# A change to a kernel

A Trainium2 kernel in raw Bass for eight cores. Each change is traced through the code before it is run; then its result is given, and at the end why.

## The inputs

From the reference program:

~~~python
kernel_name = 'mk_adj_preln_d1_adj_r2_ec2c25'
_drawn_inputs = setup_inputs
def setup_inputs(seed: int=0):
    np.random.seed(seed)
    _w = jnp.asarray
    def _rec_inputs():
        import jax
        import jax.numpy as jnp
        _gk = jax.random.key(seed)
        x = 7.22e-05 + 1 * jax.random.normal(jax.random.fold_in(_gk, 1), (32, 256, 1024), jnp.float32)
        _w = (1.0 + jnp.arange(256, dtype=jnp.float32)) ** (-0.5)
        _w = _w / _w.mean()
        _pij = jnp.clip(0.03125 * _w[:, None] * _w[None, :], 0.0, 1.0)
        _a = jax.random.uniform(jax.random.fold_in(_gk, 2), (256, 256)) < _pij
        _a = jnp.logical_or(_a, jnp.swapaxes(_a, -1, -2))
        _a = jnp.logical_or(_a, jnp.eye(256, dtype=bool))
        _af = _a.astype(jnp.float32)
        _af = _af * jax.random.uniform(jax.random.fold_in(_gk, 3), (256, 256), jnp.float32, 0.05, 0.0885215)
        adj = _af
        return (x, adj)
    x, adj = _rec_inputs()
    def _L0_gnn_setup():
        import jax, jax.numpy as jnp
        import numpy as np
        B, S, N = (8, 256, 1024)
        HID = 256
        K = 8
        def _construct_adj(x, k):
            Bn, Sn, Nn = x.shape
            fv = x.mean(axis=1)
            nf = fv / jnp.linalg.norm(fv, axis=1, keepdims=True)
            sim = nf[:, :, None] * nf[:, None, :]
            kk = min(k, Nn - 1)
            _, idx = jax.lax.top_k(sim, kk + 1)
            idx = idx[..., 1:]
            b_ix = jnp.arange(Bn)[:, None, None]
            r_ix = jnp.arange(Nn)[None, :, None]
            adj = jnp.zeros((Bn, Nn, Nn), x.dtype).at[b_ix, r_ix, idx].set(1.0)
            adj = jnp.maximum(adj, jnp.swapaxes(adj, 1, 2))
            d = jnp.arange(Nn)
            adj = adj.at[:, d, d].set(1.0)
            return adj
        def _gc(x, adj, W, b):
            deg = adj.sum(axis=2, keepdims=True)
            deg = jnp.where(deg == 0, jnp.ones_like(deg), deg)
            h = x @ W.T + b
            return jnp.einsum('bij,bjh->bih', adj / deg, h)
        key = jax.random.key(seed)
        k0, k1, k2 = jax.random.split(key, 3)
        x = jax.random.normal(k0, (B, S, N), jnp.float32)
        W1 = jax.random.normal(k1, (HID, S), jnp.float32) * 0.02
        b1 = jnp.zeros((HID,), jnp.float32)
        W2 = jax.random.normal(k2, (S, HID), jnp.float32) * 0.02
        b2 = jnp.zeros((S,), jnp.float32)
        return {'x': x, 'W1': W1, 'b1': b1, 'W2': W2, 'b2': b2}
    _L0_gnn_all = _L0_gnn_setup()
    _L0_gnn_in = {k: v for k, v in _L0_gnn_all.items() if k in ('b1', 'b2')}
    del _L0_gnn_all
    return {'x': x, 'adj': adj, 'L0_gnn_b1': _L0_gnn_in['b1'], 'L0_gnn_b2': _L0_gnn_in['b2']}
def setup_inputs(seed=0):
    import zlib
    import numpy as np
    out = dict(_drawn_inputs(seed))
    spreads = {'L0_gnn_b1': (0.0, 0.403), 'L0_gnn_b2': (0.0, 0.1)}
    factors = {}
    for name, (base, spread) in spreads.items():
        noise = np.random.default_rng([zlib.crc32(name.encode()), seed]).standard_normal(out[name].shape)
        drawn = base * np.exp(spread * noise) if base else spread * noise
        out[name] = jnp.asarray(drawn.astype(out[name].dtype))
    for name, factor in factors.items():
        out[name] = (out[name] * factor).astype(out[name].dtype)
    return out
~~~

## The kernel

This version passes the check below. Parts that the changes do not touch are left out, as marked.

~~~python
import concourse.bass as bass
from concourse import mybir
from contextlib import ExitStack
CORES = 8
def adjacency_gnn_kernel(nc, x, adj, b1, b2, out):
    F32 = mybir.dt.float32
    F16 = mybir.dt.float16
    U32 = mybir.dt.uint32
    I32 = mybir.dt.int32
    ALU = mybir.AluOpType
    ACT = mybir.ActivationFunctionType
    AX = mybir.AxisListType
    B, S, N = x.shape
    P = 128
    KT = S // P
    HALF = 512
    NH = N // HALF
    T = 8
    DEG = float(T + 1)
    HS = 1024.0
    EPS = 1e-5
    TINY = 2.0 ** -60
    RING = 3
    TILES = tuple((n, k) for n in range(B) for k in range(KT))
    TURN = {tile: t for t, tile in enumerate(TILES)}
    LAST = TILES[-1]
    NORM_ON_POOL = TILES[2:4]
    NORM_ON_DVE = tuple(tile for tile in TILES if tile not in NORM_ON_POOL)
    QUAD = 32
    NQ = P // QUAD
    QW = N // NQ
    FILLER = -2.0
    ctx = ExitStack()
    with ctx:
        def sb(name, shape, dt=F32):
            return ctx.enter_context(nc.sbuf_tensor(name, shape, dt))
        def sem(name):
            return ctx.enter_context(nc.semaphore(name))
        def sem_per_tile(name, first=0):
            return [[sem(f"{name}{n}_{k}") for k in range(KT)] if n >= first else None for n in range(B)]
        x_sb = sb("x_sb", [P, B, KT, N])
        h_f32 = sb("h_f32", [P, B, KT, N])
        h_split = sb("h_split", [P, B, 2, KT, N], F16)
        g_f32 = sb("g_f32", [P, B, KT, N])
        g_split = sb("g_split", [P, B, 2, KT, N], F16)
        result = h_f32
        adj_sb = sb("adj_sb", [P, KT, S])
        w_scaled = sb("w_scaled", [P, KT, S])
        w_raw = sb("w_raw", [P, KT, S])
        w_t32 = sb("w_t32", [P, KT, S])
# ... lines 51 to 56 stand in the diff
        rows_used = sb("rows_used", [P, 1])
        bound_row = sb("bound_row", [1, 4])
        eps_t = sb("eps_t", [P, 1])
        bias_rows = sb("bias_rows", [2 * KT, P])
        bias_t = sb("bias_t", [P, 2 * KT])
        b1_t, b2_t = bias_t[:, 0:KT], bias_t[:, KT:2 * KT]
        setup = sb("setup", [P, 8, KT])
        ROWMAX, CPOW, CINV, WSC, BABS, BND, BOUND, LARGEST = range(8)
        sc1 = sb("sc1", [P, KT, 2])
# ... lines 66 to 70 left out
        meanvar = sb("meanvar", [P, B, KT, 2])
        std = sb("std", [P, B, KT])
        nrm = sb("nrm", [P, B, 4, KT])
# ... lines 74 to 88 left out
        h_sum = sb("h_sum", [P, KT, B])
# ... lines 90 to 98 left out
        ps_ring = [ctx.enter_context(nc.psum_tensor(f"ps_ring{r}", [P, NH, HALF], F32)) for r in range(RING)]
        ps_cs = ctx.enter_context(nc.psum_tensor("ps_cs", [P, HALF], F32))
# ... lines 101 to 111 left out
        s_bound_max = sem("layer1_bound_of_all_rows")
        s_bound_all = sem("layer1_bound_on_all_partitions")
        s_large = sem("layer1_bound_copied")
        s_bias_rows = sem("biases_transposed")
        s_bias_t = sem("biases_copied")
        s_b1abs = sem("bias1_magnitude")
        s_cleared = sem("constants_cleared")
        s_ident = sem("identity_ready")
        s_ichain = sem("dve_identity_chain")
# ... lines 121 to 127 stand in the diff
        s_wscale = sem("w_scale_ready")
        s_scales = sem("scales_ready")
        s_wscaled = sem("w_scaled_ready")
        s_whi = sem("w_hi_ready")
        s_chain = sem("dve_chain")
        s_nchain = sem("dve_norm_chain")
        s_wchain = sem("dve_setup_chain")
        s_pchain = sem("pool_chain")
        s_var = sem("var_ready")
        s_std = sem("std_ready")
        s_norm = sem("norm_ready")
# ... lines 139 to 141 left out
        s_h = sem_per_tile("h_ready")
        s_hhi = sem_per_tile("h_hi_ready", 2)
        s_hlo = sem_per_tile("h_lo_ready", 2)
        s_cs = sem("colsum_done")
        s_csread = sem("colsum_read")
        s_csmax = sem("quarters_best_found")
        s_rank = sem("hubs_ranked")
        s_hubs = [sem(f"hub_products_gathered{n}") for n in range(B)]
        s_sums = sem("sums_through_layer1")
        s_hubsum = sem("hub_sum_ready")
        s_bias1 = [sem(f"bias1_ready{n}") for n in range(B)]
        s_q8 = sem("q8_ready")
        s_excess = [sem(f"hub_excess_ready{n}") for n in range(B)]
# ... lines 155 to 162 stand in the diff
        s_hubset = [sem(f"hub_columns_set{n}") for n in range(B)]
        s_gemm2 = sem("gemm2_done")
        s_xb = sem_per_tile("x_with_bias2_")
        s_o = sem_per_tile("out_ready")
        s_stored = sem("stored")
        s_flag = sem("flag_ready")
        s_flagrows = sem("flag_rows_ready")
        s_flagall = sem("flag_of_all_rows_ready")
# ... lines 171 to 180 left out
        any_x, any_h, any_g = x_sb[:, 0], x_sb[:, 1], x_sb[:, 2]
        any_y = x_sb[:, 3].rearrange("p k n -> p (k n)").rearrange("p (j s) -> p j s", j=NT)
        any_adj = h_f32[:, 0:4].rearrange("p a k n -> p (a k) n")
# ... lines 184 to 193 left out
        def any_bank(e):
            return ps_ring[e % BANKS // NH][:, e % NH, :]
# ... lines 196 to 206 left out
        PE_ORDER = (("warm_early", 8), ("warm", 10), ("weights_raw",), ("bias",), ("warm", 5),
# ... lines 208 to 216 left out
        UNITS = [(step[0].split("_")[0],) + step[1:] for step in PE_ORDER
                 if step[0] in ("gemm1_k0", "gemm2")]
        UNIT_OF = {step[:3]: step[3] for step in UNITS}
        GEMM1_ORDER = [step[1:3] for step in PE_ORDER if step[0] == "gemm1_k1"]
        GEMM2_ORDER = [step[1:3] for step in PE_ORDER if step[0] == "gemm2"]
        def unit(kind, n, m):
            return ps_ring[UNIT_OF[kind, n, m]]
# ... lines 224 to 229 left out
        def pieces_done(n, m):
            return sum(len(pieces(*tile)) for tile in GEMM2_ORDER[:GEMM2_ORDER.index((n, m))])
        SPARE = UNIT_OF["gemm2", B - 2, KT - 1]
        def in_colsum_bank(n, m, cols):
            return (n, m) == GEMM2_ORDER[0] and cols.start == 0
        def place(n, m, cols):
            if in_colsum_bank(n, m, cols):
                return ps_cs[:, cols]
            if cols.stop - cols.start < HALF and cols.stop == N:
                return ps_ring[SPARE][:, 0, 0:cols.stop - cols.start]
            start = cols.start % HALF
            return unit("gemm2", n, m)[:, cols.start // HALF, start:start + cols.stop - cols.start]
        PRODUCT1_F32 = (0, 1)
        HI_ON_ACT = (3,)
        PRODUCT2_F32 = (0,)
# ... lines 245 to 250 stand in the diff
            eng.wait_ge(s_rank, 1)
            regs = [eng.alloc_register(f"hub{n}_{t}") for t in range(T)]
            eng.load(regs, rank_idx[n:n + 1, 0:T])
            return [eng.snap(r, min_val=0, max_val=N - 1) for r in regs]
        def gather(eng, copy, columns, n):
            for m in range(KT):
                eng.wait_ge(s_aside[n][m], 1)
            for t, v in enumerate(columns):
                ins = copy(hub_p[:, n, :, t:t + 1], g_f32[:, n, :, bass.ds(v, 1)])
            ins.then_inc(s_hubs[n], 1)
        block = ctx.enter_context(nc.Block())
        @block.sync
        def _(sp):
            def load(n, k):
                sp.dma_start(x_sb[:, n, k, :], x[n, k * P:(k + 1) * P, :]).then_inc(x_in[n][k][0], 16)
            n, k = TILES[0]
            for hf in range(NH):
                cols = slice(hf * HALF, (hf + 1) * HALF)
                sp.dma_start(x_sb[:, n, k, cols], x[n, k * P:(k + 1) * P, cols]).then_inc(x_in[n][k][hf], 16)
            sp.dma_start(adj_sb[:, :, :], adj.rearrange("(m p) s -> p m s", p=P)).then_inc(in_adj, 16)
            for tile in TILES[1:]:
# ... lines 272 to 286 left out
                for k in range(KT):
                    sp.dma_start(any_x[:, k], x[n, k * P:(k + 1) * P, :]).then_inc(a_x, 16)
                sp.wait_ge(a_dve, ITEMS * n + ITEMS)
                for k in range(KT):
                    sp.dma_start(out[n, k * P:(k + 1) * P, :], any_out[:, k]).then_inc(a_stored, 16)
                sp.wait_ge(a_stored, 16 * KT * (n + 1))
            when_flagged(sp, any_sp, flag)
            sp.wait_ge(s_stored, 16 * stores)
        @block.gpsimd
# ... lines 296 to 306 stand in the diff
            pool.memset(best32[:, T * NQ:], FILLER).then_inc(s_fvset, 1)
            steps = [0]
            def link(ins):
# ... lines 310 to 315 stand in the diff
                pool.wait_ge(s_var, TURN[n, k] + 1)
                pool.wait_ge(s_inverse, NORM_ON_POOL.index((n, k)) + 1)
                link(pool.tensor_scalar(t1, meanvar[:, n, k, 1:2], EPS, y, ALU.add, ALU.mult))
                link(pool.tensor_scalar(t2, t1, y, -0.5 * HS ** -2, ALU.mult, ALU.mult))
                link(pool.tensor_scalar(scale, t2, 1.5, y, ALU.add, ALU.mult))
                pool.tensor_scalar(nmr[:, n, k:k + 1], meanvar[:, n, k, 0:1], scale, -1.0, ALU.mult, ALU.mult
                                   ).then_inc(s_norm_pool, 1)
            def w_split():
                pool.wait_ge(w_ready, 1)
# ... lines 325 to 328 left out
            def bound():
                pool.wait_ge(s_wscale, 1)
                pool.wait_ge(s_b1abs, 1)
                for m in range(KT):
                    ins = pool.tensor_scalar(setup[:, BND, m:m + 1], setup[:, ROWMAX, m:m + 1], 32.0 * S,
                                             setup[:, BABS, m:m + 1], ALU.mult, ALU.add)
# ... lines 335 to 337 left out
            def scales():
                pool.wait_ge(s_large, 1)
                large, inverse = setup[:, LARGEST, 0:1], setup[:, LARGEST, 1:2]
                pool.tensor_scalar(sc1[:, :, 0], setup[:, CPOW, :], inverse, 2.0 ** -2 / HS / DEG, ALU.mult, ALU.mult)
                pool.tensor_scalar(sc1[:, :, 1], setup[:, CPOW, :], inverse, T * 2.0 ** -2 / HS / N,
                                   ALU.mult, ALU.mult)
                pool.tensor_scalar(sc1_raw[:, :], inverse, 2.0 ** 11 / HS / DEG, None, ALU.mult)
                pool.tensor_scalar(sc2[:, :], setup[:, CPOW, :], large, 2.0 ** -24 / DEG, ALU.mult, ALU.mult)
                pool.wait_ge(s_bias_t, 1)
                pool.tensor_scalar(b1p[:, :], b1_t, inverse, 2.0 ** 11, ALU.mult, ALU.mult)
                pool.tensor_scalar(b1q[:, :], b1_t, inverse, T * 2.0 ** 11, ALU.mult, ALU.mult).then_inc(s_scales, 1)
            def h_high(n, k):
                pool.wait_ge(s_h[n][k], 1)
                pool.tensor_copy(h_split[:, n, 0, k], h_f32[:, n, k]).then_inc(s_hhi[n][k], 1)
            def h_low(n, k):
                pool.wait_ge(s_hhi[n][k], 1)
                pool.tensor_tensor(h_split[:, n, 1, k], h_f32[:, n, k], h_split[:, n, 0, k],
                                   ALU.subtract).then_inc(s_hlo[n][k], 1)
            def hub_values(n):
# ... lines 357 to 359 left out
                for m in range(KT):
                    pool.wait_ge(s_g[n][m], 1)
                    ins = pool.tensor_scalar(u2[:, n, m:m + 1], g_sum[:, n, m:m + 1], d_sum[:, n, m:m + 1],
                                             DEG / N, ALU.add, ALU.mult)
# ... lines 364 to 373 left out
            def set_hubs(n, columns):
                for m in range(KT):
                    pool.wait_ge(s_ghi[n][m], 1)
                    pool.wait_ge(s_glo[n][m], 1)
# ... lines 378 to 380 left out
                    ins = pool.tensor_copy(g_split[:, n, :, :, bass.ds(v, 1)], u_split[:, n])
                ins.then_inc(s_hubset[n], 1)
            def g_high(n, m):
                pool.wait_ge(s_q8, KT)
                pool.wait_ge(s_g[n][m], 1)
                pool.tensor_scalar(g_split[:, n, 0, m], g_f32[:, n, m], 1.0, q8[:, n, m:m + 1], ALU.mult, ALU.add
                                   ).then_inc(s_ghi[n][m], 1)
            def add_bias2(n, m):
                pool.wait_ge(s_bias_t, 1)
# ... lines 390 to 395 stand in the diff
                norm(*tile)
            add_bias2(0, 1)
            w_split()
            add_bias2(1, 0)
            scales()
            add_bias2(1, 1)
            for n in range(1, B):
                for k in range(KT):
                    if n in PRODUCT1_F32:
                        continue
                    if n not in HI_ON_ACT:
                        h_high(n, k)
                    h_low(n, k)
            hubs = [None, hub_registers(pool, 1)]
            gather(pool, pool.tensor_copy, hubs[1], 1)
# ... lines 411 to 418 stand in the diff
            hub_values(2)
            set_hubs(2, hubs[2])
            hub_values(3)
            set_hubs(3, hubs[3])
        @block.scalar
        def _(act):
            act.dma_start(bias_rows[0:KT, :], b1.rearrange("(m p) -> m p", p=P)).then_inc(in_small, 16)
            act.dma_start(bias_rows[KT:2 * KT, :], b2.rearrange("(m p) -> m p", p=P)).then_inc(in_small, 16)
# ... lines 427 to 429 left out
            def weights_scaled():
                act.wait_ge(s_wscale, 1)
                for m in range(KT):
                    nc.scalar.activation(w_scaled[:, m], adj_sb[:, m], ACT.Copy, scale=setup[:, WSC, m:m + 1]
                                         ).then_inc(s_wscaled, 1)
            def weights_back():
                act.wait_ge(w_transposed, 1)
                nc.scalar.activation(w_t32[:, :, :].rearrange("p k s -> p (k s)"), ps_ring[2][:, 1], ACT.Copy
                                     ).then_inc(w_ready, 1)
            def bound_copy():
                act.wait_ge(s_bound_all, 1)
                nc.scalar.activation(setup[:, LARGEST, :], ps_bound, ACT.Copy).then_inc(s_large, 1)
            def colsum_back():
                act.wait_ge(s_csmax, 1)
                for q in range(NQ):
                    nc.scalar.activation(fv[0:B, q * QW:(q + 1) * QW], ps_cs[QUAD * q:QUAD * q + B, 0:QW], ACT.Copy
                                         ).then_inc(s_csread, 1)
            def std_dev(n, k):
# ... lines 448 to 453 stand in the diff
                else:
                    act.wait_ge(s_norm, NORM_ON_DVE.index((n, k)) + 1)
                nc.scalar.activation(h_f32[:, n, k], x_sb[:, n, k], ACT.Relu,
                                     bias=nmr[:, n, k:k + 1], scale=rstd[:, n, k:k + 1],
                                     accum_out=h_sum[:, k, n:n + 1]).then_inc(s_h[n][k], 1)
            def h_high(n, k):
                act.wait_ge(s_h[n][k], 1)
                nc.scalar.activation(h_split[:, n, 0, k], h_f32[:, n, k], ACT.Copy).then_inc(s_hhi[n][k], 1)
            def add_bias2(n, m):
                act.wait_ge(s_bias_t, 1)
                act.wait_ge(s_h[n][m], 1)
                nc.scalar.activation(x_sb[:, n, m], x_sb[:, n, m], ACT.Identity, bias=b2_t[:, m:m + 1]
                                     ).then_inc(s_xb[n][m], 1)
            def set_aside(n, m):
                act.wait_ge(s_gemm1, GEMM1_ORDER.index((n, m)) + 1)
                nc.scalar.activation(g_f32[:, n, m], unit("gemm1", n, m)[:, :, :].rearrange("p a n -> p (a n)"),
                                     ACT.Copy).then_inc(s_aside[n][m], 1)
            def q_values():
                act.wait_ge(s_sums, 1)
                act.wait_ge(s_scales, 1)
                for m in range(KT):
                    nc.scalar.activation(q8[:, :, m], ps_sum[:, m, :], ACT.Relu, bias=b1q[:, m:m + 1],
                                         scale=sc1[:, m, 1:2]).then_inc(s_q8, 1)
            def g_tile(n, m):
                act.wait_ge(s_bias1[n], 1)
                act.wait_ge(s_aside[n][m], 1)
                nc.scalar.activation(g_f32[:, n, m], g_f32[:, n, m], ACT.Relu, bias=bq[:, n, m:m + 1],
                                     scale=product1_scale(n, m), accum_out=g_sum[:, n, m:m + 1]
                                     ).then_inc(s_g[n][m], 1)
            def set_hubs_f32(n, columns):
# ... lines 484 to 486 left out
                for v in columns[:HUBS_OF_ACT]:
                    ins = nc.scalar.activation(g_f32[:, n, :, bass.ds(v, 1)],
                                               u2[:, n].rearrange("p (m o) -> p m o", o=1), ACT.Copy)
                ins.then_inc(s_hubset[n], 1)
            def excess(n):
                act.wait_ge(s_bias1[n], 1)
                for m in range(KT):
                    nc.scalar.activation(gt[:, n, m], hub_p[:, n, m], ACT.Relu, bias=bq[:, n, m:m + 1],
                                         scale=product1_scale(n, m), accum_out=gt_sum[:, n, m:m + 1]
                                         ).then_inc(s_excess[n], 1)
            def g_high(n, m):
                act.wait_ge(s_q8, KT)
                act.wait_ge(s_g[n][m], 1)
# ... lines 500 to 506 stand in the diff
            std_dev(1, 0)
            weights_back()
            std_dev(1, 1)
            h_tile(1, 0)
            std_dev(2, 0)
            h_tile(1, 1)
            bound_copy()
            set_aside(0, 0)
            std_dev(2, 1)
            h_tile(2, 0)
            std_dev(3, 0)
            h_tile(2, 1)
            std_dev(3, 1)
            h_tile(3, 0)
            h_tile(3, 1)
# ... lines 522 to 527 left out
            gather(act, lambda dst, src: nc.scalar.activation(dst, src, ACT.Copy), hubs0, 0)
# ... lines 529 to 556 left out
            def any_act(n):
                act.wait_ge(a_var, n + 1)
                nc.scalar.activation(std[:, 0], meanvar[:, 0, :, 1], ACT.Sqrt, bias=eps_t[:, 0:1],
                                     scale=HS ** -2).then_inc(a_std, 1)
            when_flagged(act, any_act)
        @block.vector
        def _(dve):
            V = nc.vector
            class Chain:
# ... lines 566 to 571 left out
                def reach(self):
                    dve.wait_ge(self.done, self.n)
                def link(self, ins):
                    self.mark(ins)
                    self.reach()
            def st(j):
                return setup[:, j, :]
            c, cn, cw = Chain(s_chain), Chain(s_nchain), Chain(s_wchain)
            ci, cu = Chain(s_ichain), Chain(s_uchain)
            def identity():
                ci.link(V.memset(ramp[:, 0:1], 0.0))
# ... lines 583 to 589 stand in the diff
                    ins.then_inc(s_ident, 1)
                for q in range(NQ):
                    ins = V.memset(rows_used[QUAD * q:QUAD * q + B, :], 1.0)
                ins.then_inc(s_ident, 1)
            def bias_copy():
                dve.wait_ge(s_bias_rows, 1)
                V.tensor_copy(bias_t[:, :], ps_bias).then_inc(s_bias_t, 1)
# ... lines 597 to 605 stand in the diff
            def row_floor():
                cw.reach()
                cw.mark(V.tensor_scalar(st(ROWMAX), st(ROWMAX), TINY, None, ALU.max))
            def row_power():
                cw.reach()
                cw.mark(V.tensor_scalar(st(CPOW).bitcast(I32), st(ROWMAX).bitcast(I32), 0x7F800000, None,
                                        ALU.bitwise_and))
            def row_inverse():
                cw.reach()
                cw.mark(V.reciprocal(st(CINV), st(CPOW)))
            def row_scale():
                cw.reach()
                V.tensor_scalar(st(WSC), st(CINV), 2.0 ** 13, None, ALU.mult).then_inc(s_wscale, 1)
# ... lines 619 to 621 left out
            def bound_power():
                cw.reach()
                cw.mark(V.tensor_scalar(bound_row[:, 2:3].bitcast(I32), bound_row[:, 0:1].bitcast(I32),
                                       0x7F800000, None, ALU.bitwise_and))
            def bound_inverse():
                cw.reach()
                V.reciprocal(bound_row[:, 3:4], bound_row[:, 2:3]).then_inc(s_bound_max, 1)
            def bn_part(n, k, hf):
                if hf < len(x_in[n][k]):
                    dve.wait_ge(x_in[n][k][hf], 16)
                c.mark(V.bn_stats(stats[:, n, k, hf], x_sb[:, n, k, hf * HALF:(hf + 1) * HALF]))
            def bn_end(n, k):
                c.reach()
                V.bn_aggr(meanvar[:, n, k], stats[:, n, k].rearrange("p h s -> p (h s)")).then_inc(s_var, 1)
            def one(tile, n, k):
                return tile[:, n, k:k + 1]
            def inverse_std(n, k):
                dve.wait_ge(s_std, TURN[n, k] + 1)
                ins = V.reciprocal(nrm[:, n, 0, k:k + 1], one(std, n, k))
                if (n, k) in NORM_ON_POOL:
                    ins.then_inc(s_inverse, 1)
                else:
                    cn.mark(ins)
            def newton_a(n, k):
                dve.wait_ge(s_var, TURN[n, k] + 1)
                cn.reach()
                cn.mark(V.tensor_scalar(nrm[:, n, 1, k:k + 1], meanvar[:, n, k, 1:2], EPS, nrm[:, n, 0, k:k + 1],
                                        ALU.add, ALU.mult))
            def newton_b(n, k):
# ... lines 651 to 656 stand in the diff
                                        ALU.add, ALU.mult))
            def shift(n, k):
                cn.reach()
                V.tensor_scalar(one(nmr, n, k), meanvar[:, n, k, 0:1], one(rstd, n, k), -1.0,
                                ALU.mult, ALU.mult).then_inc(s_norm, 1)
            def norm(n, k):
                for step in (inverse_std, newton_a, newton_b, newton_c, shift):
                    step(n, k)
            def rank():
                rows = slice(0, B)
                last = QUAD * (NQ - 1) + B
                dve.wait_ge(s_cs, B)
                V.max(best_q[0:last, :], ps_cs[0:last, 0:QW]).then_inc(s_csmax, 1)
                dve.wait_ge(s_csmax, 1)
                dve.wait_ge(s_fvset, 3)
                for q in range(NQ):
                    c.mark(V.tensor_reduce(best32[rows, T * q:T * (q + 1)].rearrange("p (t o) -> p t o", o=1),
                                           best_q[QUAD * q:QUAD * q + B, :].rearrange("p (t o) -> p t o", o=1),
                                           AX.X, ALU.max))
                c.reach()
# ... lines 677 to 682 left out
            def doubts():
                rows = slice(0, B)
                last = QUAD * (NQ - 1) + B
                c.link(V.tensor_reduce(fv_min[0:last, :], ps_cs[0:last, 0:QW], AX.X, ALU.min))
# ... lines 687 to 695 left out
            def bias1(n):
                dve.wait_ge(s_scales, 1)
                dve.wait_ge(s_hubs[n], 1)
                V.tensor_reduce(hub_sum[:, n], hub_p[:, n], AX.X, ALU.add).then_inc(s_hubsum, 1)
                hub_sums[0] += 1
                dve.wait_ge(s_hubsum, hub_sums[0])
                for m in range(KT):
                    ins = V.tensor_scalar(bq[:, n, m:m + 1], hub_sum[:, n, m:m + 1], product1_scale(n, m), b1p[:, m:m + 1],
                                          ALU.mult, ALU.add)
                ins.then_inc(s_bias1[n], 1)
            hub_sums = [0]
            def set_aside(n, m):
                dve.wait_ge(s_gemm1, GEMM1_ORDER.index((n, m)) + 1)
                V.tensor_copy(g_f32[:, n, m], unit("gemm1", n, m)[:, :, :].rearrange("p a n -> p (a n)")
                              ).then_inc(s_aside[n][m], 1)
            def excess(n):
                dve.wait_ge(s_bias1[n], 1)
                for m in range(KT):
                    cu.mark(V.tensor_scalar(gt[:, n, m], hub_p[:, n, m], product1_scale(n, m), bq[:, n, m:m + 1],
                                            ALU.mult, ALU.add))
                cu.reach()
                cu.link(V.tensor_scalar(gt[:, n], gt[:, n], 0.0, None, ALU.max))
                V.tensor_reduce(gt_sum[:, n], gt[:, n], AX.X, ALU.add).then_inc(s_excess[n], KT)
# ... lines 719 to 722 left out
            def hub_value(n):
                cu.reach()
                for m in range(KT):
                    dve.wait_ge(s_g[n][m], 1)
                    ins = V.tensor_scalar(u2[:, n, m:m + 1], g_sum[:, n, m:m + 1], d_sum[:, n, m:m + 1],
                                          DEG / N, ALU.add, ALU.mult)
# ... lines 729 to 733 left out
                cu.reach()
# ... lines 735 to 737 left out
            def add_q(n, m):
                dve.wait_ge(s_q8, KT)
                dve.wait_ge(s_g[n][m], 1)
                V.tensor_scalar(g_f32[:, n, m], g_f32[:, n, m], q8[:, n, m:m + 1], None, ALU.add
                                ).then_inc(s_gq[m], 1)
            def g_low(n, m):
                dve.wait_ge(s_q8, KT)
                dve.wait_ge(s_ghi[n][m], 1)
                V.scalar_tensor_tensor(g_split[:, n, 1, m], g_f32[:, n, m], q8[:, n, m:m + 1],
                                       g_split[:, n, 0, m], ALU.add, ALU.subtract).then_inc(s_glo[n][m], 1)
            def output(n, m, wanted=None):
                dve.wait_ge(s_xb[n][m], 1)
                for z, cols in enumerate(pieces(n, m)):
                    if wanted is not None and z not in wanted:
                        continue
                    dve.wait_ge(s_gemm2, pieces_done(n, m) + z + 1)
                    V.scalar_tensor_tensor(result[:, n, m, cols], place(n, m, cols),
                                           sc2[:, m:m + 1], x_sb[:, n, m, cols], ALU.mult, ALU.add
                                           ).then_inc(s_o[n][m], 1)
            identity()
# ... lines 758 to 765 stand in the diff
            bn_part(0, 1, 1)
            row_power()
            bn_end(0, 1)
            row_inverse()
            bias_copy()
            row_scale()
            norm(0, 1)
            bn_part(1, 0, 0)
            bn_part(1, 0, 1)
            bn_end(1, 0)
            for tile, then in zip(TILES[2:], TILES[3:]):
                bn_part(*then, 0)
                inverse_std(*tile)
                if tile == TILES[3]:
                    bound_power()
                if tile not in NORM_ON_POOL:
                    newton_a(*tile)
                bn_part(*then, 1)
                if tile not in NORM_ON_POOL:
                    newton_b(*tile)
                if tile == TILES[3]:
# ... lines 787 to 791 left out
                if tile == TILES[2]:
                    bound_largest()
            norm(*LAST)
# ... lines 795 to 807 left out
            bias1(2)
            g_low(1, 0)
            hub_excess_of_mean(1)
            hub_value(1)
            g_low(1, 1)
            output(0, 0)
            output(0, 1, (0,))
            bias1(3)
            g_low(2, 0)
# ... lines 817 to 825 stand in the diff
            output(3, 0)
            output(3, 1)
            dve.wait_ge(s_chain, c.n)
            def any_dve(n):
                dve.wait_ge(a_x, 16 * KT * (n + 1))
                c.link(V.memset(any_ones, 1.0))
                c.link(V.tensor_scalar(setup[:, CINV], setup[:, CPOW], 2.0 ** -13, None, ALU.mult))
                for k in range(KT):
                    for hf in range(NH):
                        c.link(V.bn_stats(stats[:, 0, k, hf], any_x[:, k, hf * HALF:(hf + 1) * HALF]))
                    c.link(V.bn_aggr(meanvar[:, 0, k], stats[:, 0, k].rearrange("p h s -> p (h s)")))
                V.tensor_scalar(nrm[:, 0, 1], meanvar[:, 0, :, 1], EPS, HS ** -2, ALU.add, ALU.mult
# ... lines 838 to 840 left out
                y, v, t1, t2 = (nrm[:, 0, z] for z in range(4))
                c.link(V.reciprocal(y, std[:, 0]))
                c.link(V.scalar_tensor_tensor(t1, y, -0.5, v, ALU.mult, ALU.mult))
                c.link(V.tensor_tensor(t2, t1, y, ALU.mult))
                c.link(V.scalar_tensor_tensor(t1, t2, 1.5, y, ALU.add, ALU.mult))
                c.link(V.tensor_scalar(rstd[:, 0], t1, 1.0 / HS, None, ALU.mult))
                c.link(V.scalar_tensor_tensor(nmr[:, 0], meanvar[:, 0, :, 0], -1.0, rstd[:, 0], ALU.mult, ALU.mult))
                for k in range(KT):
                    c.link(V.tensor_scalar(any_h[:, k], any_x[:, k], rstd[:, 0, k:k + 1], nmr[:, 0, k:k + 1],
                                           ALU.mult, ALU.add))
# ... lines 851 to 858 left out
                for hf in range(NH):
                    filled(IT_SUM + hf)
                    read(V.tensor_scalar(half(any_sum, hf), any_bank(IT_SUM + hf)[0:1, :], 0.0, None, ALU.add))
# ... lines 862 to 869 left out
                c.link(V.tensor_scalar(row_some, row_zero, -1.0, 1.0, ALU.mult, ALU.add))
                c.link(V.memset(row_tie, 0.0))
                V.memset(row_tie[:, 1:1 + T], 1.0).then_inc(a_rows, 1)
                for j in range(NT):
                    filled(IT_Y1 + j)
                    read(V.tensor_copy(any_y[:, j], any_bank(IT_Y1 + j)[:, 0:S]))
# ... lines 876 to 890 left out
                for u in range(UN):
# ... lines 892 to 894 left out
                    c.link(V.tensor_tensor(dst, any_bank(IT_G + u), half(any_rdeg, hf), ALU.mult))
                    c.link(V.tensor_scalar(dst, dst, setup[:, CINV, m:m + 1], b1_t[:, m:m + 1], ALU.mult, ALU.add))
                    read(V.tensor_scalar(dst, dst, 0.0, None, ALU.max))
                for j in range(NT):
                    filled(IT_Y2 + j)
                    read(V.tensor_copy(any_y[:, j], any_bank(IT_Y2 + j)[:, 0:S]))
                for u in range(UN):
# ... lines 902 to 904 left out
                    c.link(V.tensor_tensor(dst, any_bank(IT_OUT + u), half(any_rdeg, hf), ALU.mult))
                    c.link(V.tensor_scalar(dst, dst, setup[:, CINV, m:m + 1], b2_t[:, m:m + 1], ALU.mult, ALU.add))
                    read(V.tensor_tensor(dst, dst, half(any_x[:, m], hf), ALU.add))
                dve.wait_ge(s_chain, c.n)
            when_flagged(dve, any_dve)
        @block.tensor
        def _(pe):
            MM = nc.tensor.matmul
            pe.wait_ge(consts, 3)
            def weights_raw():
                pe.wait_ge(in_adj, 16)
# ... lines 916 to 927 stand in the diff
                        ins = nc.tensor.transpose(ps_ring[2][:, 1, at:at + P], w_scaled[:, m, k * P:(k + 1) * P],
                                                  ident[:, :])
                ins.then_inc(w_transposed, 1)
            def colsum(n, first=0, end=KT):
# ... lines 932 to 938 stand in the diff
                    ins.then_inc(s_cs, 1)
            TERMS = ((0, 0), (1, 0), (0, 1))
            def unit_free(kind, n, m):
                at = UNITS.index((kind, n, m, UNIT_OF[kind, n, m]))
                last = [step for step in UNITS[:at] if step[3] == UNIT_OF[kind, n, m]]
                if last:
                    before, bn, bm, _ = last[-1]
                    if before == "gemm1":
                        pe.wait_ge(s_aside[bn][bm], 1)
                    else:
                        pe.wait_ge(s_o[bn][bm], NH)
            def gemm1(n, m, k):
# ... lines 951 to 957 stand in the diff
                    products = [(w_t32[:, k], h_f32[:, n, k], s_h[n][k])]
                else:
                    pe.wait_ge(w_ready, 1 + KT)
                    products = [(w_t[:, w, k], h_split[:, n, l, k], (s_hhi, s_hlo)[l][n][k]) for w, l in TERMS]
                for z, (w, src, ready) in enumerate(products):
                    pe.wait_ge(ready, 1)
                    for hf in range(NH):
                        ins = MM(unit("gemm1", n, m)[:, hf], w[:, m * P:(m + 1) * P],
# ... lines 966 to 969 left out
            def gemm1_k0(n, m):
                gemm1(n, m, 0)
            def gemm1_k1(n, m):
                gemm1(n, m, 1)
            def gemm2(n, m):
# ... lines 975 to 979 left out
                for cols in pieces(n, m):
# ... lines 981 to 988 left out
                    for z, (w, src) in enumerate(terms):
                        ins = MM(place(n, m, cols), w[:, m * P:(m + 1) * P], src[:, cols],
# ... lines 991 to 995 left out
            def bound_to_all():
                pe.wait_ge(s_bound_max, 1)
                MM(ps_bound, ones[:, :], bound_row[:, 2:4], start=True, stop=True).then_inc(s_bound_all, 1)
            def bias():
                pe.wait_ge(in_small, 32)
                nc.tensor.transpose(ps_bias, bias_rows[:, :], ident[0:2 * KT, 0:2 * KT]).then_inc(s_bias_rows, 1)
            def sums():
                pe.wait_ge(s_large, 1)
                for m in range(KT):
                    for k in range(KT):
                        ins = MM(ps_sum[:, m, :], w_t32[:, k, m * P:(m + 1) * P], h_sum[:, k, :],
                                 start=k == 0, stop=k == KT - 1)
                ins.then_inc(s_sums, 1)
            def flag():
                pe.wait_ge(s_flagrows, NQ + 2)
                pe.wait_ge(s_q8, KT)
                last = QUAD * (NQ - 1) + B
                MM(ps_flag, rows_used[0:last, :], flags[0:last, :], start=True, stop=True).then_inc(s_flagall, 1)
            def warm_early(count):
                for _ in range(count):
                    MM(ps_ring[2][0:64, 0, 0:64], onehot[:, :], onehot[:, :], start=True, stop=True)
            def warm(count):
                pe.wait_ge(s_ident, NQ + 1)
                for _ in range(count):
                    MM(ps_ring[2][:, 0, 0:P], ident[:, :], ident[:, :], start=True, stop=True)
            for step in PE_ORDER:
                {"colsum": colsum, "gemm1_k0": gemm1_k0, "gemm1_k1": gemm1_k1, "gemm2": gemm2, "sums": sums,
                 "warm": warm, "warm_early": warm_early, "weights": weights, "weights_raw": weights_raw, "bias": bias,
                 "bound_row": bound_row_of_all, "bound_all": bound_to_all, "flag": flag}[step[0]](*(step[1:] if step[0] == "colsum" else step[1:3]))
            def any_pe(n):
                def item(e, pairs, rows=P, cols=HALF):
# ... lines 1027 to 1030 left out
                    for z, (lhs, rhs) in enumerate(pairs):
                        ins = MM(any_bank(e)[0:rows, 0:cols], lhs, rhs, start=z == 0, stop=z == len(pairs) - 1)
# ... lines 1033 to 1035 left out
                def products(e, src):
                    for j in range(NT):
                        item(e + j, [(src[:, k, j * P:(j + 1) * P], any_w[:, k, :]) for k in range(KT)], cols=S)
# ... lines 1039 to 1080 left out
~~~

## The check

Each version is built for the chip and then run in the instruction-level simulator with its race detector on. The run must end, and the outputs must be finite and agree with the reference within bounds. A version can fail by a data race, a semaphore race, a deadlock, NaN or inf, wrong values, a read of memory that it has not written, or a refusal by the build. The simulator fills memory that was never written with NaN and refuses most reads of bytes that still belong to an earlier tile.

## Change 1, to the kernel above

~~~diff
--- before.py
+++ after.py
@@ -51,6 +51,9 @@
         w_t = sb("w_t", [P, 2, KT, S], F16)
         ident = sb("ident", [P, P])
         onehot = sb("onehot", [P, 2 * 32])
+        scalehot = sb("scalehot", [P, 2 * 32])
+        minus_mean = sb("minus_mean", [P, 1])
+        centred_sum = sb("centred_sum", [P, 1])
         ramp = sb("ramp", [P, QUAD])
         ramp_t = sb("ramp_t", [P, QUAD])
         ones = sb("ones", [1, P])
@@ -121,7 +124,8 @@
         w_transposed = sem("w_transposed")
         w_ready = sem("w_ready")
         w_raw_transposed = sem("w_raw_transposed")
-        w_raw_ready = sem("w_raw_ready")
+        w_raw_ready = [sem(f"w_raw_ready{k}") for k in range(KT)]
+        s_centre = sem("minus_mean_ready")
         x_in = [[[sem(f"x_in{n}_{k}_{hf}") for hf in range(NH if (n, k) == TILES[0] else 1)] for k in range(KT)]
                 for n in range(B)]
         s_fvset = sem("ranking_buffers_set")
@@ -155,8 +159,8 @@
         s_gemm1 = sem("gemm1_done")
         s_aside = sem_per_tile("product1_set_aside")
         s_g = sem_per_tile("g_ready")
-        s_ghi = sem_per_tile("g_hi_ready")
-        s_glo = sem_per_tile("g_lo_ready")
+        s_ghi = sem_per_tile("g_hi_ready", 1)
+        s_glo = sem_per_tile("g_lo_ready", 1)
         s_gq = [sem(f"g_with_q_ready{k}") for k in range(KT)]
         s_u = [sem(f"hub_value_ready{n}") for n in range(B)]
         s_uchain = sem("dve_hub_value_chain")
@@ -245,6 +249,11 @@
         HUB_VALUE_ON_DVE = (0, 1)
         HUBS_OF_ACT = 4
         PRODUCT1_RAW = (0,)
+        CENTRED = TILES[0]
+        RAW_UNITS = (2, UNIT_OF["gemm1", 0, 1])
+        def raw_bank(k):
+            return ps_ring[RAW_UNITS[k]][:, 1]
+        first_scale = scalehot[:, QUAD:QUAD + 1]
         def product1_scale(n, m):
             return sc1_raw[:, 0:1] if n in PRODUCT1_RAW else sc1[:, m, 0:1]
         def hub_registers(eng, n):
@@ -296,11 +305,12 @@
         def _(pool):
             pool.memset(ident[:, :], 0.0).then_inc(s_cleared, 1)
             pool.memset(onehot[:, :], 0.0).then_inc(s_cleared, 1)
+            pool.memset(scalehot[:, :], 0.0).then_inc(s_cleared, 1)
             pool.memset(eps_t[:, :], EPS * HS ** -2).then_inc(consts, 1)
             pool.memset(ones[:, :], 1.0).then_inc(consts, 1)
             pool.memset(rows_used[:, :], 0.0).then_inc(s_cleared, 1)
             pool.memset(flags[:, :], 0.0).then_inc(s_cleared, 1)
-            pool.wait_ge(s_cleared, 4)
+            pool.wait_ge(s_cleared, 5)
             pool.memset(onehot[:, 32:33], 1.0).then_inc(consts, 1)
             pool.memset(best1[:, :], FILLER).then_inc(s_fvset, 1)
             pool.memset(fv[:, N:N + 8], FILLER).then_inc(s_fvset, 1)
@@ -310,6 +320,11 @@
                 steps[0] += 1
                 ins.then_inc(s_pchain, 1)
                 pool.wait_ge(s_pchain, steps[0])
+            def centred_total():
+                n, k = CENTRED
+                pool.wait_ge(s_norm, 1)
+                pool.wait_ge(s_h[n][k], 1)
+                link(pool.tensor_scalar(h_sum[:, k, n:n + 1], centred_sum[:, :], first_scale, None, ALU.mult))
             def norm(n, k):
                 y, t1, t2 = (nrm[:, n, z, k:k + 1] for z in range(3))
                 scale = rstd[:, n, k:k + 1]
@@ -390,6 +405,7 @@
                 pool.wait_ge(s_h[n][m], 1)
                 pool.tensor_scalar(x_sb[:, n, m], x_sb[:, n, m], 1.0, b2_t[:, m:m + 1], ALU.mult, ALU.add
                                    ).then_inc(s_xb[n][m], 1)
+            centred_total()
             bound()
             add_bias2(0, 0)
             for tile in NORM_ON_POOL:
@@ -411,8 +427,8 @@
             hubs[0] = hub_registers(pool, 0)
             hubs += [hub_registers(pool, 2)]
             set_hubs_f32(0, hubs[0])
+            gather(pool, pool.tensor_copy, hubs[2], 2)
             g_high(1, 0)
-            gather(pool, pool.tensor_copy, hubs[2], 2)
             hubs += [hub_registers(pool, 3)]
             gather(pool, pool.tensor_copy, hubs[3], 3)
             set_hubs(1, hubs[1])
@@ -448,6 +464,14 @@
                 act.wait_ge(s_var, TURN[n, k] + 1)
                 nc.scalar.activation(std[:, n, k:k + 1], meanvar[:, n, k, 1:2], ACT.Sqrt, bias=eps_t[:, 0:1],
                                      scale=HS ** -2).then_inc(s_std, 1)
+            def h_centred(n, k):
+                act.wait_ge(s_centre, 1)
+                nc.scalar.activation(h_f32[:, n, k], x_sb[:, n, k], ACT.Relu, bias=minus_mean[:, 0:1], scale=1.0,
+                                     accum_out=centred_sum[:, 0:1]).then_inc(s_h[n][k], 1)
+            def weights_raw_back(k):
+                act.wait_ge(w_raw_transposed, 1)
+                nc.scalar.activation(w_raw[:, k], raw_bank(k)[:, k * S:(k + 1) * S], ACT.Copy
+                                     ).then_inc(w_raw_ready[k], 1)
             def h_tile(n, k):
                 if (n, k) in NORM_ON_POOL:
                     act.wait_ge(s_norm_pool, NORM_ON_POOL.index((n, k)) + 1)
@@ -500,7 +524,8 @@
                 nc.scalar.activation(g_split[:, n, 0, m], g_f32[:, n, m], ACT.Identity,
                                      bias=q8[:, n, m:m + 1]).then_inc(s_ghi[n][m], 1)
             std_dev(0, 0)
-            h_tile(0, 0)
+            h_centred(0, 0)
+            weights_raw_back(1)
             std_dev(0, 1)
             weights_scaled()
             h_tile(0, 1)
@@ -583,7 +608,7 @@
                 for w in (1, 2, 4, 8, 16):
                     ci.link(V.tensor_scalar(ramp[:, w:2 * w], ramp[:, 0:w], float(w), None, ALU.add))
                 ci.link(V.transpose(ramp_t[:, :], ramp[:, :]))
-                dve.wait_ge(s_cleared, 4)
+                dve.wait_ge(s_cleared, 5)
                 for q in range(NQ):
                     rows = slice(QUAD * q, QUAD * (q + 1))
                     ins = V.tensor_tensor(ident[rows, rows], ramp[rows, :], ramp_t[rows, :], ALU.is_equal)
@@ -597,9 +622,11 @@
                 V.tensor_reduce(st(BABS).rearrange("p (m o) -> p m o", o=1),
                                 ps_bias[:, 0:KT].rearrange("p (m o) -> p m o", o=1), AX.X, ALU.max,
                                 apply_absolute_value=True).then_inc(s_b1abs, 1)
-            def weights_raw_back():
+            def weights_raw_back(k):
                 dve.wait_ge(w_raw_transposed, 1)
-                V.tensor_copy(w_raw[:, :, :].rearrange("p k s -> p (k s)"), ps_ring[2][:, 1]).then_inc(w_raw_ready, 1)
+                dve.wait_ge(s_norm, 1)
+                V.tensor_scalar(w_raw[:, k], raw_bank(k)[:, k * S:(k + 1) * S], first_scale, None, ALU.mult
+                                ).then_inc(w_raw_ready[k], 1)
             def row_max():
                 dve.wait_ge(in_adj, 16)
                 cw.mark(V.tensor_reduce(st(ROWMAX), adj_sb[:, :, :], AX.X, ALU.max, apply_absolute_value=True))
@@ -651,6 +678,14 @@
                 cn.reach()
                 cn.mark(V.tensor_scalar(nrm[:, n, 2, k:k + 1], nrm[:, n, 1, k:k + 1], nrm[:, n, 0, k:k + 1],
                                         -0.5 * HS ** -2, ALU.mult, ALU.mult))
+            def centre(n, k):
+                dve.wait_ge(s_var, TURN[n, k] + 1)
+                V.tensor_scalar(minus_mean[:, 0:1], meanvar[:, n, k, 0:1], -1.0, None, ALU.mult).then_inc(s_centre, 1)
+            def newton_c_centred(n, k):
+                cn.reach()
+                dve.wait_ge(s_cleared, 5)
+                ins = V.tensor_scalar(first_scale, nrm[:, n, 2, k:k + 1], 1.5, nrm[:, n, 0, k:k + 1], ALU.add, ALU.mult)
+                ins.then_inc(s_norm, 1)
             def newton_c(n, k):
                 cn.reach()
                 cn.mark(V.tensor_scalar(one(rstd, n, k), nrm[:, n, 2, k:k + 1], 1.5, nrm[:, n, 0, k:k + 1],
@@ -758,8 +793,12 @@
             for hf in range(NH):
                 bn_part(0, 0, hf)
             bn_end(0, 0)
-            norm(0, 0)
-            weights_raw_back()
+            centre(0, 0)
+            inverse_std(0, 0)
+            newton_a(0, 0)
+            newton_b(0, 0)
+            newton_c_centred(0, 0)
+            weights_raw_back(0)
             row_max()
             bn_part(0, 1, 0)
             row_floor()
@@ -817,9 +856,10 @@
             g_low(2, 1)
             output(0, 1, (1,))
             output(1, 0)
+            output(1, 1, (0,))
             g_low(3, 0)
             g_low(3, 1)
-            output(1, 1)
+            output(1, 1, (1,))
             output(2, 0)
             flag_out()
             output(2, 1)
@@ -916,12 +956,13 @@
                 for k in range(KT):
                     for m in range(KT):
                         at = (k * KT + m) * P
-                        ins = nc.tensor.transpose(ps_ring[2][:, 1, at:at + P], adj_sb[:, m, k * P:(k + 1) * P],
+                        ins = nc.tensor.transpose(raw_bank(k)[:, at:at + P], adj_sb[:, m, k * P:(k + 1) * P],
                                                   ident[:, :])
                 ins.then_inc(w_raw_transposed, 1)
             def weights():
                 pe.wait_ge(s_wscaled, KT)
-                pe.wait_ge(w_raw_ready, 1)
+                for ready in w_raw_ready:
+                    pe.wait_ge(ready, 1)
                 for k in range(KT):
                     for m in range(KT):
                         at = (k * KT + m) * P
@@ -932,7 +973,8 @@
                 for k in range(first, end):
                     pe.wait_ge(s_h[n][k], 1)
                     for q in range(NQ):
-                        ins = MM(ps_cs[QUAD * q:QUAD * (q + 1), 0:QW], onehot[:, QUAD - n:2 * QUAD - n],
+                        hot = scalehot if (n, k) == CENTRED else onehot
+                        ins = MM(ps_cs[QUAD * q:QUAD * (q + 1), 0:QW], hot[:, QUAD - n:2 * QUAD - n],
                                  h_f32[:, n, k, q * QW:(q + 1) * QW],
                                  start=(n == 0 and k == 0), stop=(n == B - 1 and k == KT - 1))
                 if end == KT:
@@ -951,7 +993,9 @@
                 if k == 0:
                     unit_free("gemm1", n, m)
                 if n in PRODUCT1_RAW:
-                    pe.wait_ge(w_raw_ready, 1)
+                    pe.wait_ge(w_raw_ready[k], 1)
+                    if k == 0 and UNIT_OF["gemm1", n, m] in RAW_UNITS:
+                        pe.wait_ge(w_raw_ready[RAW_UNITS.index(UNIT_OF["gemm1", n, m])], 1)
                     products = [(w_raw[:, k], h_f32[:, n, k], s_h[n][k])]
                 elif n in PRODUCT1_F32:
                     pe.wait_ge(w_ready, 1)
~~~

### Trace

1. The hunks, in order.
   - New SBUF tensors `scalehot` [P,64], `minus_mean` and `centred_sum` [P,1].
   - `w_raw_ready` becomes one semaphore per k; `s_centre` is added; `s_ghi` and `s_glo` exist only for n >= 1.
   - `RAW_UNITS`, `raw_bank(k)` and `first_scale` = `scalehot[:, 32:33]` are defined.
   - Pool: a fifth clear, `centred_total()` before `bound()`, and `gather(...2)` ahead of `g_high(1, 0)`.
   - ACT: `h_centred(0, 0)` replaces `h_tile(0, 0)`, followed by `weights_raw_back(1)`.
   - DVE: `centre`, `newton_c_centred`, `weights_raw_back(0)` with a scale, and `output(1, 1)` split in two.
   - PE: raw transposes go to `raw_bank(k)`, `colsum` selects `scalehot`, and gemm1 and `weights` have new waits.

2. Clears. Pool increments `s_cleared` for ident, onehot, scalehot, rows_used and flags, which makes five. Pool and DVE identity both wait for 5, so neither can pass with one clear pending. `consts` still gets eps_t, ones and onehot, three, matching PE's `wait_ge(consts, 3)`. `newton_c_centred` also waits for 5 before it writes column 32 of scalehot, so the memset is ordered before it.

3. Semaphore tables. w_raw_ready adds one, s_centre adds one, and s_ghi and s_glo drop four: net minus two. The printed n = 0 path uses `set_hubs_f32` and `add_q`, not g_high or g_low, so a `None` entry is not reached there. The added SBUF is 264 bytes a partition, which is small.

4. Is the algebra the same? The old h was relu(rstd*x - mean*rstd). The new one is relu(x - mean) with a positive per-partition factor rstd left out. `newton_c_centred` uses the old expression, so the factor includes HS. Gemm1 for n = 0, k = 0 contracts over those partitions with `w_raw[:, 0]`, whose partitions are the same rows, multiplied by `first_scale`. Tile (0,1) is still normalised by `h_tile`, and `w_raw[:, 1]` is a plain copy. The colsum for n = 0, k = 0 uses columns 32:64 of scalehot: rstd in the first and zero in the other 31, so row 0 of each quadrant gets the sum. `h_sum[:, 0, 0]` is centred_sum times first_scale. Values agree up to rounding.

5. Who orders `h_sum[:, 0, 0]` before `sums`? Pool waits `s_norm` 1 and `s_h[0][0]`, then `link` waits for completion through s_pchain. `bound()` follows, its result feeds the bound row, then `s_bound_max`, `bound_to_all` and `bound_copy` with `s_large`. PE `sums` waits `s_large`. Some middle lines are left out, but the printed ends form that chain. The operands are SBUF, legal for Pool.

6. s_norm counts. (0,0) gives 1 in `newton_c_centred`; (0,1) gives 2 in `shift`. `h_tile(0,1)` waits index 1 + 1 = 2. `weights_raw_back(0)` waits for 1 before reading first_scale as a scalar, so the stale-scalar hazard of back-to-back Vector instructions, which the Trainium skill's Vector engine page describes, is closed. `minus_mean` is written after `s_var` 1 and read by ACT after s_centre.

7. PSUM. k = 0 writes columns 0:256 of `ps_ring[2][:, 1]`; k = 1 writes at = 256 and 384 in bank 1 of gemm1(0,1)'s unit. The readers slice 0:256 and 256:512, which match. Could both be one bank? If that unit were 2, `weights()` would transpose scaled data into an accumulating gemm1 bank even before the change, so 0 or 1 is implied. DVE and ACT then read different banks, which satisfies the collision rule on the Trainium skill's PSUM page. gemm1_k0(0,1) waits `w_raw_ready[1]` before writing that bank; gemm1_k0(0,0) waits `w_raw_ready[0]`. `weights` waits both before overwriting ring 2. The placement of ps_bias is left out.

8. Is scalehot written before colsum reads it? `colsum(0)` at k = 0 waits only `s_h[0][0]`. That comes from `h_centred`, gated by `s_centre`, which DVE gives before the Newton steps. So s_h[0][0] does not imply column 32 is ready. One ordering that can exist is through PE's queue: an earlier `gemm1_k0(0, m)` or `weights` waits `w_raw_ready[0]`, which DVE gives after s_norm 1. PE_ORDER after the second warm step is left out. If gemm1_k0(0,0) stands ahead, the read is closed; if a colsum of (0,0) stands before any PE wait that follows s_norm 1, PE and DVE touch column 32 unordered. The printed lines do not settle it.

9. Moved gather. Pool now waits `s_aside[2][0]` and `[2][1]` before giving `s_ghi[1][0]`. Does product 2 need g_high(1,0)? DVE already runs `bias1(2)`, which waits `s_hubs[2]`, before `g_low(1, 0)`, so gemm2 of n = 1 already needed the gather to finish first. Nothing else printed consumes s_ghi[1][0] before then, so no new cycle forms.

10. Split output. `output(1, 1, (0,))` needs the first piece of gemm2(1,1), which does not use g_low of n = 3. `(1,)` follows later. `unit_free` expects NH = 2 increments of s_o, so two pieces fit and both are emitted. The last tiles' g_low is only delayed.

11. ACT order: `weights_raw_back(1)` waits `w_raw_transposed`, which needs adj, consts and ident only, because PE_ORDER puts weights_raw early. DVE's `newton_a` needs std_dev(0,0), already issued. No loop is formed.

12. Weighing. Values, counts, banks and moved waits close. The riskiest new access is PE's read of `scalehot[:, 32:64]`, closed by `pe.wait_ge(w_raw_ready[k], 1)` if gemm1_k0(0,0) precedes the first colsum. The split into k0 and k1 halves makes that order plausible, so a pass is the forecast, with a data race on scalehot as the main alternative.

Verdict before the run: it passes the check (chance of passing: 62 in 100).

### Result

The version passed the check. It also gave the right result on a Trainium2 chip.

## Why change 1 passed

A near version failed with a data race:

~~~text
PsumBankConflict: PSUM bank conflict (core 0): DVE READ(ps_ring2) and the earlier Activation READ(ps_ring2) both use PSUM bank 5, partitions 0-31, and nothing orders them: the earlier instruction is Activation instruction #6 and engine DVE is only synchronized with Activation instructions through #4.
Prior Instruction I-687 : ACT Activation wait:S[w_raw_transposed]>=1 out=[dt.float32@w_raw_set+256:[[512, 128], [1, 256]]] in=[dt.float32@ps_ring2_set+768:[[1024, 128], [1, 256]], 0, 1, 0] func=ActivationFunctionType.Copy  update:S[w_raw_ready1]++1
[cut]
~~~

From that version to this one:

~~~diff
--- before.py
+++ after.py
@@ -251,4 +251,7 @@
         PRODUCT1_RAW = (0,)
         CENTRED = TILES[0]
+        RAW_UNITS = (2, UNIT_OF["gemm1", 0, 1])
+        def raw_bank(k):
+            return ps_ring[RAW_UNITS[k]][:, 1]
         first_scale = scalehot[:, QUAD:QUAD + 1]
         def product1_scale(n, m):
@@ -468,5 +471,5 @@
             def weights_raw_back(k):
                 act.wait_ge(w_raw_transposed, 1)
-                nc.scalar.activation(w_raw[:, k], ps_ring[2][:, 1, k * S:(k + 1) * S], ACT.Copy
+                nc.scalar.activation(w_raw[:, k], raw_bank(k)[:, k * S:(k + 1) * S], ACT.Copy
                                      ).then_inc(w_raw_ready[k], 1)
             def h_tile(n, k):
@@ -623,5 +626,5 @@
                 dve.wait_ge(w_raw_transposed, 1)
                 dve.wait_ge(s_norm, 1)
-                V.tensor_scalar(w_raw[:, k], ps_ring[2][:, 1, k * S:(k + 1) * S], first_scale, None, ALU.mult
+                V.tensor_scalar(w_raw[:, k], raw_bank(k)[:, k * S:(k + 1) * S], first_scale, None, ALU.mult
                                 ).then_inc(w_raw_ready[k], 1)
             def row_max():
@@ -954,5 +957,5 @@
                     for m in range(KT):
                         at = (k * KT + m) * P
-                        ins = nc.tensor.transpose(ps_ring[2][:, 1, at:at + P], adj_sb[:, m, k * P:(k + 1) * P],
+                        ins = nc.tensor.transpose(raw_bank(k)[:, at:at + P], adj_sb[:, m, k * P:(k + 1) * P],
                                                   ident[:, :])
                 ins.then_inc(w_raw_transposed, 1)
@@ -992,4 +995,6 @@
                 if n in PRODUCT1_RAW:
                     pe.wait_ge(w_raw_ready[k], 1)
+                    if k == 0 and UNIT_OF["gemm1", n, m] in RAW_UNITS:
+                        pe.wait_ge(w_raw_ready[RAW_UNITS.index(UNIT_OF["gemm1", n, m])], 1)
                     products = [(w_raw[:, k], h_f32[:, n, k], s_h[n][k])]
                 elif n in PRODUCT1_F32:
~~~

The place most likely to break is the split evacuation of the raw transposes. ACT now copies the k = 1 half while DVE scales the k = 0 half, and both wait for `w_raw_transposed`. DVE's further wait, `s_norm` 1, is on its own count, so nothing orders the two reads. The PSUM page states that two engines on one bank and quadrant collide, reads against reads included.

`def raw_bank(k)` with `RAW_UNITS = (2, UNIT_OF["gemm1", 0, 1])` keeps them apart. The near version read `ps_ring[2][:, 1, ...]` on both engines. Its message names exactly that pair: DVE READ and Activation READ of ps_ring2, bank 5, partitions 0-31. The printed ACT instruction writes `w_raw` at offset 256 and reads ps_ring2 at offset 768, which is half 1 plus 256 columns.

Moving half the data into the unit of gemm1(0,1) creates a reuse hazard. The added `pe.wait_ge(w_raw_ready[RAW_UNITS.index(...)], 1)` covers it: PE waits for ACT's copy before gemm1_k0(0,1) overwrites the bank. `weights` waits both semaphores before it reuses ring 2.

The scaled colsum also needs column 32 of `scalehot`. The wait on `w_raw_ready[0]` follows `s_norm` 1, so it covers this once a PE step carrying that wait precedes the first colsum. That order is in left-out lines; the pass is consistent with it.

The trace in hindsight. The forecast was right. Step 7 decided it: separate banks for the two readers, and the wait before gemm1_k0(0,1) reuses one.

Step 7's reason that the unit must be 0 or 1 was an inference, since `PE_ORDER` is left out. The near message supports it: with both reads in one bank the detector objects, and here it did not.

Step 8 rested on left-out lines. The pass settles that the simulator saw column 32 written in order before the colsum read, though the exact PE step stays unprinted. Step 5 also crossed left-out lines of the bound chain; the pass leaves no unordered read of `h_sum`. Step 3's printed uses, and the build, settle that no `None` semaphore is reached.

To carry over. When one PSUM evacuation is split between ACT and DVE with no order between them, check that their sources lie in different banks, and that each newly borrowed bank's next matmul waits for the engine that reads it.
